# A change to a kernel

A Trainium2 kernel in raw Bass. Each change is traced through the code before it is run; then its result is given, and at the end why.

## The inputs

The reference program's inputs, by name, type and shape:

~~~text
x: float32 [50000, 96]
src: int32 [50000]
dst: int32 [50000]
edge_attr_32: float32 [50000, 32]
L0_gnn_W: float32 [96, 96]
L0_gnn_b: float32 [96]
L1_gnn_W1_msg: float32 [96, 96]
L1_gnn_W1_edge: float32 [32, 96]
L1_gnn_W1_root: float32 [96, 96]
L1_gnn_b1: float32 [96]
L1_gnn_W2_msg: float32 [96, 96]
L1_gnn_W2_edge: float32 [32, 96]
L1_gnn_W2_root: float32 [96, 96]
L1_gnn_b2: float32 [96]
L2_gnn_W: float32 [96, 96]
L2_gnn_b: float32 [96]
L3_gnn_W: float32 [96, 96]
L3_gnn_att_src: float32 [96]
L3_gnn_att_dst: float32 [96]
L3_gnn_bias: float32 [96]
~~~

## The kernel

This version passes the check below. Parts that the changes do not touch are left out, as marked.

~~~python
import numpy as np
import concourse.bass as bass
from concourse import mybir
from contextlib import ExitStack
F32 = mybir.dt.float32
I32 = mybir.dt.int32
F16 = mybir.dt.float16
ALU = mybir.AluOpType
ACT = mybir.ActivationFunctionType
D = 96
DE = 32
Q = 8
# ... lines 13 to 15 left out
LATE = 43
# ... lines 17 to 54 left out
NL = len(STARTS) - 2
# ... lines 56 to 81 left out
def due(step, late):
    return [step] if 0 <= step < NL else [NL] if step == NL + late else []
# ... lines 84 to 154 left out
        k.before = sb("before", [128, 128])
# ... lines 156 to 171 left out
        k.through = sb("through", [D, 128])
# ... lines 173 to 408 left out
def entry(nc, k, stage, x, dst_before, starts, xs):
# ... lines 410 to 418 left out
    with ctx:
# ... lines 420 to 438 left out
        after = sb("after", [128, 128])
# ... lines 440 to 449 left out
        spare = k.O[:, HELD_BACK * Q:LATE * Q, :].rearrange("p a b -> p (a b)")
        turned_hi = k.O[:, LATE * Q:K, :].rearrange("p a b -> p (a b)")[:, 0:TILES * 64].bitcast(F16)
# ... lines 452 to 512 left out
        def _(pool):
# ... lines 514 to 517 left out
            for c in range(LATE):
# ... lines 519 to 730 left out
def layer0(nc, k, stage, old, x, xraw, xs, hist, t1, r1, W0, b0, Wm, Wr, b):
    SLOTS = 4
    HALF = Q // 2
    ctx = ExitStack()
    with ctx:
# ... lines 736 to 762 left out
        placed = [k.sem(f"l0_placed{c}") for c in range(LATE, NCH + 1)]
# ... lines 764 to 766 left out
        chained = sem("chained")
# ... lines 768 to 784 left out
        LAST = NL + 2
        block = ctx.enter_context(nc.Block())
        @block.sync
        def _(sp):
# ... lines 789 to 795 left out
            def load_raw(c):
                s = c % SLOTS
                if c >= SLOTS:
                    sp.wait_ge(turned_s, fours(c - SLOTS + 1))
                    sp.wait_ge(counted, c - SLOTS + 1)
                    sp.wait_ge(chained, c - SLOTS + 2)
# ... lines 802 to 805 left out
            for t in range(LAST + 1):
                if t >= 2 and t + 2 < RAW:
                    load_raw(t + 2)
                if t < NCH - 1:
                    sp.wait_ge(chained, t + 1)
# ... lines 811 to 820 left out
        def _(pool):
            for c in range(LATE, NCH + 1):
                for q in range(tiles(c)):
                    at = cols(c).start + q
                    pool.indirect_dma_start(k.O[:, at, :], None, x,
                                            bass.IndirectOffsetOnAxis(k.nidx[:, at:at + 1], 0))\
                        .then_inc(placed[c - LATE], 16)
            for c in range(RAW, NL):
                s = c % SLOTS
                if SLOTS <= c < NCH:
                    pool.wait_ge(turned_s, fours(c - SLOTS + 1))
                    pool.wait_ge(counted, c - SLOTS + 1)
                    pool.wait_ge(chained, c - SLOTS + 2)
# ... lines 834 to 844 left out
        def _(dve):
# ... lines 846 to 848 left out
            def chain(c):
# ... lines 850 to 867 left out
                done.then_inc(chained, 1)
            def close():
# ... lines 870 to 872 left out
                dve.tensor_tensor(F[:, 0, 0:ROW], F[:, 0, 0:ROW], sums, ALU.add).then_inc(chained, 1)
            def join(c):
                u, n, v = c % 2, width(c), inv[:, c % 4, 0:width(c)]
                block = STARTS[c] // Q if c < NL else NCH
                if c == NL or STARTS[c] % Q == 0:
                    if block < LATE:
                        early = k.early_placed
                        dve.wait_ge(early[block % len(early)], 128 * (block // len(early)) + 16 * tiles(block))
                    else:
                        dve.wait_ge(placed[block - LATE], 16 * tiles(block))
                    for q in range(0, tiles(block), 2):
                        a, n2 = cols(block).start + q, min(2, tiles(block) - q)
                        dve.tensor_tensor(k.O[:, a:a + n2, :], k.O[:, a:a + n2, :],
                                          b0r[:, :].unsqueeze(1).to_broadcast([128, n2, D]), ALU.add)
                dve.wait_ge(counted, c + 1)
                dve.reciprocal(v, v)
                dve.drain()
                if c < NL:
                    dve.tensor_tensor(v, v, k.lastok[:, span(c)], ALU.mult)
                    dve.drain()
                dve.wait_ge(mixed, c + 1)
                for q in range(n):
                    at = STARTS[c] + q
                    last = dve.scalar_tensor_tensor(k.O[:, at, :], N[:, q, 0:D], inv[:, c % 4, q:q + 1],
                                                    k.O[:, at, :], ALU.mult, ALU.add)
                last.then_inc(joined, 1)
                dve.drain()
                norm_stats(dve, lambda q: k.O[:, STARTS[c] + q, :], n, st, mv, u, measured)
            def factors(c):
                u, n = c % 2, width(c)
                dve.wait_ge(rooted, c + 1)
                dve.reciprocal(rstd[:, u, 0:n], rstd[:, u, 0:n])
                dve.drain()
                norm_shift(dve, mv, rstd, shift, u, n, factored)
            for t in range(LAST + 1):
                if t < NCH:
                    chain(t)
                if 1 <= t < NL + 2:
                    join(t - 1)
                    factors(t - 1)
# ... lines 913 to 922 left out
        def _(act):
            def count(c):
                act.wait_ge(chained, c + 1)
# ... lines 926 to 928 left out
            def root(c):
                u, n = c % 2, width(c)
                act.wait_ge(measured, c + 1)
                act.activation(rstd[:, u, 0:n], mv[:, u, 0:n, 1], ACT.Sqrt, bias=k.eps[:, :]).then_inc(rooted, 1)
            def apply(c):
                act.wait_ge(factored, c + 1)
                own = lambda q: k.O[:, STARTS[c] + q, :]
                norm_apply(act, own, own, rstd, shift, c % 2, width(c)).then_inc(normed, 1)
# ... lines 937 to 957 left out
            for t in range(LAST + 1):
# ... lines 959 to 965 left out
                if 1 <= t < NL + 2:
                    root(t - 1)
                    apply(t - 1)
# ... lines 969 to 971 left out
        def _(pe):
# ... lines 973 to 979 left out
            def turn_s(c, i):
                pe.wait_ge(chained, c + 1)
# ... lines 982 to 1000 left out
            for t in range(LAST + 1):
                if t == NCH:
                    pe.wait_ge(chained, NL)
# ... lines 1004 to 1014 left out
def layer1(nc, k, stage, old, name, table, root_rows, hist, edge_k, We, to, node):
    first = name == "a"
    SLOTS = 4
    HELD = 3
    ctx = ExitStack()
    with ctx:
# ... lines 1021 to 1029 left out
        R = sb("R", [128, HELD, Q, D])
# ... lines 1031 to 1061 left out
        chained = sem("chained")
# ... lines 1063 to 1075 left out
        LAST = NL + 1
        block = ctx.enter_context(nc.Block())
        @block.sync
        def _(sp):
# ... lines 1080 to 1104 left out
            def keep(h):
                sp.wait_ge(chained, h + 1)
                sp.dma_start(sums_of(hist, h), tile(h)).then_inc(kept[STARTS[h] // Q % SLOTS], 16)
            load(0)
            for t in range(LAST + 1):
# ... lines 1110 to 1122 left out
        def _(pool):
            for c in range(NL):
                s = c % SLOTS
                if SLOTS <= c < NCH:
                    pool.wait_ge(joined, c - SLOTS + 1)
                    pool.wait_ge(chained, c - SLOTS + 2)
# ... lines 1129 to 1139 left out
        def _(dve):
# ... lines 1141 to 1144 left out
            def chain(c):
# ... lines 1146 to 1165 left out
                done.then_inc(chained, 1)
# ... lines 1167 to 1178 left out
            def join(c):
                n, s = width(c), c % HELD
                r = R[:, s, 0:n, :]
                dve.wait_ge(rows_in[s], 16 * (c // HELD + 1))
                dve.drain()
                if c < NL:
                    for q in range(n):
                        at = STARTS[c] + q
                        last = dve.scalar_tensor_tensor(R[:, s, q, :], tile(c)[:, q, :], k.lastok[:, at:at + 1],
                                                        R[:, s, q, :], ALU.mult, ALU.add)
                else:
                    last = dve.tensor_tensor(r, F[:, :, :], r, ALU.add)
                dve.drain()
                if first:
                    for q in range(n):
                        last = dve.scalar_tensor_tensor(r[:, q, :], r[:, q, :], LEAK, r[:, q, :], ALU.mult, ALU.max)
                    last.then_inc(joined, 1)
                else:
                    dve.scalar_tensor_tensor(leaked[:, 0:n, :], r, LEAK, r, ALU.mult, ALU.max).then_inc(joined, 1)
                    dve.drain()
                    dve.tensor_tensor(k.O[:, span(c), :], k.O[:, span(c), :], leaked[:, 0:n, :], ALU.add)
                    dve.drain()
                    norm_stats(dve, lambda q: k.O[:, STARTS[c] + q, :], n, st, mv, c % 2, measured)
            def factors(c):
                dve.wait_ge(rooted, c + 1)
                norm_shift(dve, mv, rstd, shift, c % 2, width(c), factored)
# ... lines 1205 to 1209 left out
            for t in range(LAST + 1):
# ... lines 1211 to 1215 left out
                if not first and t >= 1:
                    factors(t - 1)
# ... lines 1218 to 1221 left out
                if t < NL + 1:
                    join(t)
# ... lines 1224 to 1229 left out
        def _(act):
# ... lines 1231 to 1245 left out
            def root(c):
                u, n = c % 2, width(c)
                act.wait_ge(measured, c + 1)
                act.activation(lg[:, u, 0:n], mv[:, u, 0:n, 1], ACT.Ln, bias=k.eps[:, :])
                act.drain()
                act.activation(rstd[:, u, 0:n], lg[:, u, 0:n], ACT.Exp, scale=-0.5).then_inc(rooted, 1)
            def apply(c):
                u, n = c % 2, width(c)
                act.wait_ge(factored, c + 1)
                own = lambda q: k.O[:, STARTS[c] + q, :]
                norm_apply(act, own, own, rstd, shift, u, n).then_inc(normed, 1)
                act.drain()
                if c >= 1:
                    act.wait_ge(weighted, c)
                act.activation(m[:, 0:n, :], k.O[:, span(c), :], ACT.Relu).then_inc(relued, 1)
                act.drain()
                if c >= 2:
                    act.wait_ge(stored[u], 16 * (c // 2))
                act.activation(t_out[:, u, 0:n, 0:D], m[:, 0:n, :], ACT.Exp, bias=k.msg_eps[:, :]).then_inc(exped, 1)
            for t in range(LAST + 1):
# ... lines 1266 to 1270 left out
                elif t >= 1:
                    root(t - 1)
                    apply(t - 1)
        @block.tensor
        def _(pe):
            pe.wait_ge(weights, 64 if first else 16)
            pe.wait_ge(ready, 1)
            def edges(c):
# ... lines 1279 to 1281 left out
                else:
                    if WAYS <= c < NCH:
                        pe.wait_ge(chained, c - WAYS + 1)
# ... lines 1285 to 1296 left out
            def close():
                pe.wait_ge(chained, NL)
# ... lines 1299 to 1304 left out
                    pe.wait_ge(copied, c)
                turn(pe, psT, lambda q: R[:, c % HELD, q, :], width(c), k.ident).then_inc(turned, 1)
            def multiply(c):
                pe.wait_ge(copied, c + 1)
                if c >= 1:
                    pe.wait_ge(taken_r, c)
                for q in range(width(c)):
                    last = pe.matmul(P[:, q, 0:2 * D], xT[:, q * 128:(q + 1) * 128], w[:, :], start=True, stop=True)
                last.then_inc(multiplied, 1)
            edges(0)
            for t in range(LAST + 1):
                if first and t >= 1:
                    multiply(t - 1)
                for c in entering(t + 1):
                    edges(c)
                if t == NL:
                    close()
                if first and t < NL + 1:
                    turn_rows(t)
def layer2(nc, k, stage, old, table, hist, t4, Wg, bg, Wa, att, ba):
    SLOTS = 3
    W2 = 2 * D
    ctx = ExitStack()
    with ctx:
        def sb(name, shape, dt=F32):
            return ctx.enter_context(nc.sbuf_tensor("l2_" + name, shape, dt))
        def ps(name, banks):
            return ctx.enter_context(nc.psum_tensor("l2_" + name, [128, banks * 512], F32))
        def sem(name):
            return stage.sem("l2_" + name)
        wg = sb("wg", [D + 1, D])
        w4 = sb("w4", [D + 1, D + 2])
        waT = sb("waT", [D, D])
        att_in = sb("att_in", [D, 2])
        G = sb("G", [128, SLOTS, Q, W2])
        F = sb("F", [128, 1, W2])
        inv = sb("inv", [128, 2, Q, D])
        vT = sb("vT", [D + 1, Q * 128])
        xT = sb("xT", [D + 1, Q * 128])
        st = sb("st", [128, Q, 6])
        mv = sb("mv", [128, 2, Q, 2])
        lg = sb("lg", [128, 2, Q])
        rstd = sb("rstd", [128, 2, Q])
        shift = sb("shift", [128, 2, Q])
        t_out = sb("t_out", [128, 2, Q, D + 2])
        carry = sb("carry", [128, W2])
        psT, psX, psN, psP = ps("psT", 2), ps("psX", 2), ps("psN", 2), ps("psP", 2)
        N = psN[:, :].rearrange("p (q d) -> p q d", q=Q)
        W4 = D + 2
        PACK = 5
        P0 = psP[:, 0:PACK * W4].rearrange("p (q d) -> p q d", q=PACK)
        P1 = psP[:, 512:512 + (Q - PACK) * W4].rearrange("p (q d) -> p q d", q=Q - PACK)
        sums = psT[:, 512:512 + W2]
        def parts(n):
            return [(0, min(n, PACK), P0)] + ([(PACK, n, P1)] if n > PACK else [])
        weights = sem("weights")
        ready = sem("ready")
        set_up = sem("set_up")
        widened = sem("widened")
        gathered = Landed(k, "l2", SLOTS)
        kept = [sem(f"kept{s}") for s in range(SLOTS)]
        headed = k.sem("l2_headed")
        chained = sem("chained")
        carried = sem("carried")
        copied = sem("copied")
        inverted = sem("inverted")
        joined = sem("joined")
        turned_v = sem("turned_v")
        copied_v = sem("copied_v")
        mixed = sem("mixed")
        added = sem("added")
        measured = sem("measured")
        rooted = sem("rooted")
        factored = sem("factored")
        normed = sem("normed")
        turned_x = sem("turned_x")
        copied_x = sem("copied_x")
        multiplied = sem("multiplied")
        taken = sem("taken")
        taken_own = sem("taken_own")
# ... lines 1385 to 1391 stand in the diff
            clear(sp, old.sems)
            sp.dma_start(wg[0:D, :], Wg).then_inc(weights, 16)
            sp.dma_start(wg[D:D + 1, :], bg).then_inc(weights, 16)
            sp.dma_start(w4[0:D, 0:D], Wa).then_inc(weights, 16)
            sp.dma_start(att_in[:, :], att).then_inc(weights, 16)
            sp.wait_ge(ready, 1)
            sp.dma_start(w4[D:D + 1, 0:D], ba).then_inc(weights, 16)
            for t in range(LAST + 1):
# ... lines 1400 to 1406 stand in the diff
            for u in range(2):
                sp.wait_ge(stored[u], 16 * rounds(NL + 1, u, 2))
        @block.gpsimd
        def _(pool):
            for c in range(NL):
# ... lines 1412 to 1417 stand in the diff
                    pool.indirect_dma_start(tile(c)[:, q, :], None, table,
                                            bass.IndirectOffsetOnAxis(k.src[:, at:at + 1], 0))\
                        .then_inc(gathered.of(c), 16)
            for s in range(SLOTS):
                pool.wait_ge(kept[s], 16 * kept_before(s, SLOTS))
            pool.indirect_dma_start(F[:, 0, :], None, hist, bass.IndirectOffsetOnAxis(k.hrow[:, 0:1], 0))\
                .then_inc(headed, 16)
        @block.vector
        def _(dve):
            dve.memset(w4[D:D + 1, :], 0.0).then_inc(ready, 1)
            dve.memset(vT[D:D + 1, :], 1.0)
            dve.memset(xT[D:D + 1, :], 1.0).then_inc(ready, 1)
            dve.wait_ge(set_up, 1)
            dve.tensor_copy(waT[:, :], psT[0:D, 0:D]).then_inc(widened, 1)
            dve.wait_ge(set_up, 2)
            dve.tensor_copy(w4[0:D, D:D + 2], psX[0:D, 0:2]).then_inc(widened, 1)
            def chain(c):
                S = tile(c)
                dve.wait_ge(gathered.of(c), gathered.by(c))
                dve.drain()
                for q in range(width(c)):
                    at = STARTS[c] + q
                    if at:
                        before = S[:, q - 1, :] if q else tile(c - 1)[:, width(c - 1) - 1, :]
                        done = dve.scalar_tensor_tensor(S[:, q, :], before, k.cont[:, at:at + 1], S[:, q, :],
                                                        ALU.mult, ALU.add)
                        if q < width(c) - 1:
                            dve.drain()
                done.then_inc(chained, 1)
            def close():
                dve.wait_ge(carried, 1)
                dve.tensor_copy(carry[:, :], sums).then_inc(copied, 1)
                dve.wait_ge(headed, 16)
                select_head(dve, k, F, tile, W2)
                dve.tensor_tensor(F[:, 0, :], F[:, 0, :], carry[:, :], ALU.add).then_inc(chained, 1)
            def join(c):
                u, n = c % 2, width(c)
                v = inv[:, u, 0:n, :]
                dve.wait_ge(inverted, c + 1)
                dve.tensor_tensor(v, v, tile(c)[:, :, D:W2], ALU.mult)
                dve.drain()
                if c < NL:
                    for q in range(n):
                        at = STARTS[c] + q
                        last = dve.scalar_tensor_tensor(inv[:, u, q, :], inv[:, u, q, :], k.lastok[:, at:at + 1],
                                                        k.O[:, at, :], ALU.mult, ALU.add)
                else:
                    last = dve.tensor_tensor(v, v, k.O[:, span(c), :], ALU.add)
                last.then_inc(joined, 1)
            def measure(c):
                u, n = c % 2, width(c)
                dve.wait_ge(mixed, c + 1)
                dve.tensor_tensor(k.O[:, span(c), :], k.O[:, span(c), :], N[:, 0:n, 0:D], ALU.add).then_inc(added, 1)
                dve.drain()
                norm_stats(dve, lambda q: k.O[:, STARTS[c] + q, :], n, st, mv, u, measured)
            def factors(c):
                dve.wait_ge(rooted, c + 1)
                norm_shift(dve, mv, rstd, shift, c % 2, width(c), factored)
            def take_own(c):
# ... lines 1477 to 1493 stand in the diff
            def invert(c):
                u, n = c % 2, width(c)
                v = inv[:, u, 0:n, :]
                act.wait_ge(chained, c + 1)
                if c >= 2:
                    act.wait_ge(turned_v, c - 1)
                act.activation(v, tile(c)[:, :, 0:D], ACT.Ln)
                act.drain()
                act.activation(v, v, ACT.Exp, scale=-1.0).then_inc(inverted, 1)
            def copy_v(c):
                act.wait_ge(turned_v, c + 1)
                if c >= 1:
                    act.wait_ge(mixed, c)
                act.activation(vT[0:D, 0:width(c) * 128], psT[0:D, 0:width(c) * 128], ACT.Copy).then_inc(copied_v, 1)
            def root(c):
                u, n = c % 2, width(c)
                act.wait_ge(measured, c + 1)
                act.activation(lg[:, u, 0:n], mv[:, u, 0:n, 1], ACT.Ln, bias=k.eps[:, :])
                act.drain()
                act.activation(rstd[:, u, 0:n], lg[:, u, 0:n], ACT.Exp, scale=-0.5).then_inc(rooted, 1)
            def apply(c):
                act.wait_ge(factored, c + 1)
                own = lambda q: k.O[:, STARTS[c] + q, :]
                norm_apply(act, own, own, rstd, shift, c % 2, width(c)).then_inc(normed, 1)
            def copy_x(c):
                act.wait_ge(turned_x, c + 1)
                if c >= 1:
                    act.wait_ge(multiplied, c)
                act.activation(xT[0:D, 0:width(c) * 128], psX[0:D, 0:width(c) * 128], ACT.Copy).then_inc(copied_x, 1)
            def take(c):
                u, n = c % 2, width(c)
                act.wait_ge(multiplied, c + 1)
                if c >= 2:
                    act.wait_ge(stored[u], 16 * (c // 2))
                    act.wait_ge(taken_own, c - 1)
                for a, z, P in parts(n):
                    last = act.activation(t_out[:, u, a:z, :], P[:, 0:z - a, :], ACT.Copy)
                last.then_inc(taken, 1)
# ... lines 1532 to 1549 stand in the diff
            pe.wait_ge(ready, 2)
            pe.transpose(psT[0:D, 0:D], w4[0:D, 0:D], k.ident[0:D, 0:D]).then_inc(set_up, 1)
            pe.wait_ge(widened, 1)
            pe.matmul(psX[0:D, 0:2], waT[:, :], att_in[:, :], start=True, stop=True).then_inc(set_up, 1)
            pe.wait_ge(widened, 2)
            def turn_v(c):
                pe.wait_ge(joined, c + 1)
                if c >= 1:
                    pe.wait_ge(copied_v, c)
                turn(pe, psT, lambda q: inv[:, c % 2, q, :], width(c), k.ident).then_inc(turned_v, 1)
            def mix(c):
                pe.wait_ge(copied_v, c + 1)
                if c >= 1:
                    pe.wait_ge(added, c)
                for q in range(width(c)):
                    last = pe.matmul(N[:, q, 0:D], vT[:, q * 128:(q + 1) * 128], wg[:, :], start=True, stop=True)
                last.then_inc(mixed, 1)
            def turn_x(c):
                pe.wait_ge(normed, c + 1)
                if c >= 1:
                    pe.wait_ge(copied_x, c)
                turn(pe, psX, lambda q: k.O[:, STARTS[c] + q, :], width(c), k.ident).then_inc(turned_x, 1)
            def multiply(c):
                pe.wait_ge(copied_x, c + 1)
                if c >= 1:
                    pe.wait_ge(taken, c)
                for a, z, P in parts(width(c)):
                    for q in range(a, z):
                        last = pe.matmul(P[:, q - a, :], xT[:, q * 128:(q + 1) * 128], w4[:, :],
# ... lines 1579 to 1591 stand in the diff
                    pe.matmul(sums, k.carry_from[:, :], tile(NL - 1)[:, width(NL - 1) - 1, :], start=True, stop=True)\
                      .then_inc(carried, 1)
def layer3(nc, k, stage, t4, hist, out):
    SLOTS = 4
    W3 = D + 1
    SCORE, TOP = D, D + 1
    ctx = ExitStack()
    with ctx:
        def sb(name, shape, dt=F32):
            return ctx.enter_context(nc.sbuf_tensor("l3_" + name, shape, dt))
        def ps(name):
            return ctx.enter_context(nc.psum_tensor("l3_" + name, [128, 512], F32))
        def sem(name):
            return stage.sem("l3_" + name)
        G = sb("G", [128, SLOTS, Q, YW])
        F = sb("F", [128, 1, YW])
        H = sb("H", [128, 2, Q, YW])
        own_score = sb("own_score", [128, K + 1])
        to_score = sb("to_score", [128, K])
        not_last = sb("not_last", [128, K])
        top = sb("top", [128, K + 1])
        fixed = sb("fixed", [128, 1])
        start = sb("start", [128, 1])
        e = sb("e", [128, Q])
        dd = sb("dd", [128, 2, 4, Q])
        ex = sb("ex", [128, 2, 4, Q])
        mx = sb("mx", [128, 2, Q])
        share = sb("share", [128, 2, 2, Q])
        total = sb("total", [128, Q])
        ones = sb("ones", [128, 128])
        masked = sb("masked", [128, 128])
        diag = sb("diag", [128, 128])
        X = sb("X", [128, 128])
        XT = sb("XT", [128, 128])
        fixed_top = sb("fixed_top", [128, 4])
        e_out = sb("e_out", [128, 3, Q, D])
        st = sb("st", [128, Q, 6])
        mv = sb("mv", [128, 2, Q, 2])
        rstd = sb("rstd", [128, 2, Q])
        shift = sb("shift", [128, 2, Q])
        psR, psX, psF = ps("psR"), ps("psX"), ps("psF")
        psY = ctx.enter_context(nc.psum_tensor("l3_psY", [128, 1024], F32))
        tanhs = psY[:, :].rearrange("p (q d) -> p q d", q=Q)[:, :, 0:D]
        gathered = Landed(k, "l3", SLOTS)
        kept = [sem(f"kept{s}") for s in range(SLOTS)]
        rows_in = [sem(f"rows_in{u}") for u in range(2)]
        headed = k.sem("l3_headed")
        fixed_ready = sem("fixed_ready")
        started = sem("started")
        scored = sem("scored")
        scaled = sem("scaled")
        exped = sem("exped")
        chained = sem("chained")
        diagonal = sem("diagonal")
        spread_top = sem("spread_top")
        maxed = sem("maxed")
        weighted = sem("weighted")
        turned = sem("turned")
        copied = sem("copied")
        carried = sem("carried")
        weighed = sem("weighed")
        mixed = sem("mixed")
        joined = sem("joined")
        tanhed = sem("tanhed")
        summed = sem("summed")
        measured = sem("measured")
        rooted = sem("rooted")
        factored = sem("factored")
        normed = sem("normed")
        scattered = [k.sem(f"l3_scattered{u}") for u in range(2)]
        tile = lambda c: place(G, c) if c < NL else F[:, :, :]
        LAST = NL + 1
        block = ctx.enter_context(nc.Block())
        @block.sync
        def _(sp):
            for t in range(NL + 2):
                if t < NL + 1:
                    if t >= 2:
                        sp.wait_ge(mixed, t - 1)
                    sp.dma_start(H[:, t % 2, 0:width(t), :], part_of(t4, t)).then_inc(rows_in[t % 2], 16)
                c = t - 1
                if 0 <= c < NCH - 1:
                    sp.wait_ge(chained, c + 1)
                    sp.dma_start(sums_of(hist, c), tile(c)).then_inc(kept[STARTS[c] // Q % SLOTS], 16)
        @block.gpsimd
        def _(pool):
            def gather(c):
                s = c % SLOTS
                if SLOTS <= c < NCH:
                    pool.wait_ge(joined, c - SLOTS + 1)
                    pool.wait_ge(chained, c - SLOTS + 2)
# ... lines 1683 to 1711 left out
        def _(dve):
# ... lines 1713 to 1756 left out
            def chain(c):
# ... lines 1758 to 1765 left out
                done.then_inc(chained, 1)
# ... lines 1767 to 1784 left out
            def close():
# ... lines 1786 to 1789 left out
                dve.scalar_tensor_tensor(F[:, 0, 0:W3], F[:, 0, 0:W3], diag[:, 0:1], psF[:, 0:W3],
                                         ALU.mult, ALU.add).then_inc(chained, 1)
# ... lines 1792 to 1804 left out
            def join(c):
                u, n = c % 2, width(c)
                dve.wait_ge(mixed, c + 1)
                for q in range(n):
                    last = dve.scalar_tensor_tensor(e_out[:, c % 3, q, :], tile(c)[:, q, 0:D], share[:, u, 0, q:q + 1],
                                                    e_out[:, c % 3, q, :], ALU.mult, ALU.add)
                last.then_inc(joined, 1)
            def measure(c):
                u, n = c % 2, width(c)
                dve.wait_ge(tanhed, c + 1)
                dve.tensor_tensor(e_out[:, c % 3, 0:n, :], tanhs[:, 0:n, :], k.O[:, span(c), :], ALU.add)\
                   .then_inc(summed, 1)
                dve.drain()
                norm_stats(dve, lambda q: e_out[:, c % 3, q, :], n, st, mv, u, measured)
            def factors(c):
                u, n = c % 2, width(c)
                dve.wait_ge(rooted, c + 1)
                dve.reciprocal(rstd[:, u, 0:n], rstd[:, u, 0:n])
                dve.drain()
                norm_shift(dve, mv, rstd, shift, u, n, factored)
            for t in range(LAST + 1):
                if t < NL:
                    score(t)
                if t >= 1:
                    measure(t - 1)
                    factors(t - 1)
# ... lines 1831 to 1835 left out
                if t < NL + 1:
                    weigh(t)
                    join(t)
        @block.scalar
        def _(act):
# ... lines 1841 to 1874 left out
            def root(c):
                u, n = c % 2, width(c)
                act.wait_ge(measured, c + 1)
                act.activation(rstd[:, u, 0:n], mv[:, u, 0:n, 1], ACT.Sqrt, bias=k.eps[:, :]).then_inc(rooted, 1)
            def apply(c):
                u, n = c % 2, width(c)
                act.wait_ge(factored, c + 1)
                norm_apply(act, lambda q: e_out[:, c % 3, q, :], lambda q: k.O[:, STARTS[c] + q, :], rstd, shift, u, n)\
                    .then_inc(normed, 1)
            for t in range(LAST + 1):
                if t < NL:
                    exps(t)
                if t >= 1:
                    root(t - 1)
                    apply(t - 1)
# ... lines 1890 to 1895 left out
        def _(pe):
# ... lines 1897 to 1903 left out
            pe.wait_ge(chained, NL)
# ... lines 1905 to 1938 left out
~~~

## The check

Each version is built for the chip and then run in the instruction-level simulator with its race detector on. The run must end, and the outputs must be finite and agree with the reference within bounds. A version can fail by a data race, a semaphore race, a deadlock, NaN or inf, wrong values, a read of memory that it has not written, or a refusal by the build. The simulator fills memory that was never written with NaN and refuses most reads of bytes that still belong to an earlier tile.

## Change 1, to the kernel above

~~~diff
--- before.py
+++ after.py
@@ -1385,7 +1385,7 @@
         stored = [sem(f"stored{u}") for u in range(2)]
         tile = lambda c: place(G, c) if c < NL else F[:, :, :]
         LATE = 0
-        LAST = NL + LATE + 6
+        LAST = NL + LATE + 5
         block = ctx.enter_context(nc.Block())
         @block.sync
         def _(sp):
@@ -1400,7 +1400,7 @@
                 if t < NCH - 1:
                     sp.wait_ge(chained, t + 1)
                     sp.dma_start(sums_of(hist, t), tile(t)).then_inc(kept[t % SLOTS], 16)
-                for c in due(t - 6, LATE):
+                for c in due(t - 5, LATE):
                     u, n = c % 2, width(c)
                     sp.wait_ge(taken, c + 1)
                     sp.dma_start(part_of(t4, c), t_out[:, u, 0:n, :]).then_inc(stored[u], 16)
@@ -1412,6 +1412,7 @@
                 s = c % SLOTS
                 if SLOTS <= c < NCH:
                     pool.wait_ge(joined, c - SLOTS + 1)
+                    pool.wait_ge(chained, c - SLOTS + 2)
                     pool.wait_ge(kept[s], 16 * (c // SLOTS))
                 for q in range(width(c)):
                     at = STARTS[c] + q
@@ -1477,17 +1478,17 @@
                 dve.wait_ge(taken, c + 1)
                 dve.tensor_copy(k.own[:, span(c), :], t_out[:, c % 2, 0:width(c), D:D + 2]).then_inc(taken_own, 1)
             for t in range(LAST + 1):
-                for c in due(t - 4, LATE):
-                    factors(c)
-                for c in due(t - 3, LATE):
-                    measure(c)
                 for c in entering(t):
                     chain(c)
-                for c in due(t - 1, LATE):
-                    join(c)
+                for c in due(t - 2, LATE):
+                    measure(c)
                 if t == NL:
                     close()
-                for c in due(t - 6, LATE):
+                for c in due(t, LATE):
+                    join(c)
+                for c in due(t - 2, LATE):
+                    factors(c)
+                for c in due(t - 5, LATE):
                     take_own(c)
         @block.scalar
         def _(act):
@@ -1532,18 +1533,18 @@
             act.preload_act_table_set("natural_log_exp_and_others")
             act.wait_ge(ready, 2)
             for t in range(LAST + 1):
-                for c in due(t - 2, LATE):
+                for c in due(t - 1, LATE):
                     copy_v(c)
-                for c in due(t - 6, LATE):
+                for c in due(t - 5, LATE):
                     take(c)
-                for c in due(t - 5, LATE):
+                for c in due(t - 4, LATE):
                     copy_x(c)
-                for c in due(t - 4, LATE):
-                    apply(c)
-                for c in due(t - 3, LATE):
-                    root(c)
                 for c in due(t, LATE):
                     invert(c)
+                for c in due(t - 3, LATE):
+                    apply(c)
+                for c in due(t - 2, LATE):
+                    root(c)
         @block.tensor
         def _(pe):
             pe.wait_ge(weights, 80)
@@ -1579,13 +1580,13 @@
                                          start=True, stop=True)
                 last.then_inc(multiplied, 1)
             for t in range(LAST + 1):
-                for c in due(t - 2, LATE):
+                for c in due(t - 1, LATE):
                     mix(c)
-                for c in due(t - 5, LATE):
+                for c in due(t - 4, LATE):
                     multiply(c)
-                for c in due(t - 4, LATE):
+                for c in due(t - 3, LATE):
                     turn_x(c)
-                for c in due(t - 1, LATE):
+                for c in due(t, LATE):
                     turn_v(c)
                 if t == NCH:
                     pe.wait_ge(chained, NL)
~~~

### Trace

1. The hunks in order.
 - `LAST` in layer2 goes from `NL + LATE + 6` to `+ 5`.
 - sync: the store of `t_out` moves from `due(t - 6)` to `due(t - 5)`; touches `taken`, `stored`, `t4`.
 - pool: new `pool.wait_ge(chained, c - SLOTS + 2)` before a gather into `G`.
 - vector: per step now chain(t), measure(t-2), close, join(t), factors(t-2), take_own(t-5).
 - scalar: now copy_v(t-1), take(t-5), copy_x(t-4), invert(t), apply(t-3), root(t-2).
 - tensor: now mix(t-1), multiply(t-4), turn_x(t-3), turn_v(t), then the `t == NCH` carry into `sums` (psT bank 1).

2. `LAST`: the latest stage runs at offset 5. With `LATE = 0`, `due(NL)` returns `[NL]`, reached at t = NL+5. Every chunk 0..NL gets every stage, and the final `stored` totals are met.

3. Does the pool wait block? Gather 3 waits for `joined` 1, `chained` 2 and `kept[0]` 16. These come from join(0), chain(1) and the DMA at sync step 0. chain(1) needs gather 1, which has no wait. Gather 10 needs join(7) and chain(8), both before chain(10). It is needed, because join(t) now precedes chain(t+1), which reads `tile(c - 1)[:, width(c - 1) - 1, :]`; the line orders that read before the overwrite.

4. First trips for deadlock. Step 0: chain(0), invert(0) on `chained` 1, join(0) on `inverted` 1, turn_v(0) on `joined` 1. Step 1: copy_v(0), then mix(0). join(1) needs invert(1), whose queue predecessor copy_v(0) needs only turn_v(0). Step 2: measure(0) needs mix(0) from tensor step 1; then join(2), then factors(0) on root(0), which follows invert(2), already released by chain(2). No cycle.

5. Middle trip t = 20. Scalar: copy_v(19) needs mix(18) and turn_v(19), both tensor step 19; take(15) needs multiply(15), step 19; copy_x(16) needs turn_x(16), step 19; invert(20) needs chain(20); apply(17) needs factors(17), vector step 19; root(18) needs measure(18), early in vector step 20. Tensor: mix(19) needs `added` 19 from measure(18); multiply(16) needs copy_x(16) and take(15); turn_x(17) needs apply(17); turn_v(20) needs join(20), which waits only invert(20). Each wait points to an earlier step or earlier place in this step.

6. The end: turn_v(NCH) now precedes the carry on tensor. Should NCH equal NL, turn_v(NL) would need join(NL), invert(NL), close and `carried`, which is issued after it: a cycle. The definitions of NCH and STARTS are left out. But `SLOTS <= c < NCH` inside `range(NL)`, and `STARTS[c] % Q == 0` with `STARTS[c] // Q`, indicate a split final block and NL > NCH. Then turn_v(NCH) needs an ordinary join, and close at NL follows the carry. For NL = NCH+1, close follows measure(NL-2), whose mix is at tensor step NCH before the carry. `entering` is also left out; entry of each piece by step NCH and before its own join is enough.

7. Does `sums` collide with psT transposes? It occupies bank 1, columns 512 to 703. Any turn_v(NCH) result wider than four tiles would reach it. In the version before, turn_v(NCH) follows the carry and could overwrite `sums` before close copied it, so its pass points to narrow pieces. The full chunk NCH-2 has been copied: turn_v(NCH) waits `copied_v` NCH. With narrow pieces, scalar stays in bank 0 and close reads bank 1.

8. Two-deep buffers. invert(c) waits `turned_v` c-1, so `inv[u]` of c-2 has been transposed. measure(c) rewrites `mv[u]` after factors(c-2), which waited `rooted`. factors(c) rewrites `shift[u]` after `rooted` c+1, and root(c) sits behind apply(c-2) and apply(c-1) on strict FIFO scalar. take(c) waits `stored[u]` and `taken_own`.

9. Same-engine read after write, which the Trainium skill says the vector pipeline flush does not make safe: join(t) reads what chain(t) wrote. The chain's increment goes through invert to `dve.wait_ge(inverted, c + 1)`, and inner links drain. factors(c) reads `mv` after measured, root, `rooted`. chain(t+1) begins with a drain.

10. PSUM: mix waits `added`, turn_x `copied_x`, multiply `taken`; all precede each overwrite. No operand or shape changes.

11. No failure was found. The riskiest access is the gather into a slot still read by the next chain, closed by `pool.wait_ge(chained, c - SLOTS + 2)`. The remaining doubt is NL against NCH at the carry. The forecast is a pass.

Verdict before the run: it passes the check (chance of passing: 81 in 100).

### Result

The version passed the check. It also gave the right result on a Trainium2 chip.

## Why change 1 passed

A near version failed with a data race:

~~~text
RaceCondition: Single-core race (core 0)
WRITE(l2_G) without proper synchronization with prior op READ(l2_G) which is DVE instruction #6202, but this WRITE is only synchronized with DVE instructions through #6201. The current op is SDMA packets on SWDGE queue 0 (qPoolDynamic) engines 0,1,2,3,4,5,6,7,8,9,10,11,12,13,14,15 (#1600 on engine 0).
[cut]
~~~

From that version to this one:

~~~diff
--- before.py
+++ after.py
@@ -1413,4 +1413,5 @@
                 if SLOTS <= c < NCH:
                     pool.wait_ge(joined, c - SLOTS + 1)
+                    pool.wait_ge(chained, c - SLOTS + 2)
                     pool.wait_ge(kept[s], 16 * (c // SLOTS))
                 for q in range(width(c)):
~~~

The deciding change is on the vector queue. `join` moves from `due(t - 1, LATE)` to `due(t, LATE)`, so join(c - 3) now precedes chain(c - 2). That chain still reads chunk c - 3's last row, through `tile(c - 1)[:, width(c - 1) - 1, :]` with c taken as c - 2. With `SLOTS = 3`, gather c overwrites that slot.

`pool.wait_ge(joined, c - SLOTS + 1)` covers the vector queue's work only through join(c - 3). `kept[s]` covers only the store of chunk c - 3, which waits for chain(c - 3). The added `pool.wait_ge(chained, c - SLOTS + 2)` reaches chain(c - 2). For gather 3 it asks for `chained` 2, that is chain(1).

In the kernel before the change, join(c - 3) ran after chain(c - 2) in the same step, so `joined` alone covered the read.

The near version lacks only this line. Its message names a SWDGE write of `l2_G`, ordered with the vector engine through #6201 but not with the read #6202. Likely #6202 is chain(c - 2)'s read of the previous tile's last row; the message prints neither opcode nor chunk.

The rule comes from the code and the message: an overwrite of a slot must be ordered after its last reader. The chip run also gave the right result.

The trace in hindsight. Step 3 decided it: it ties the new wait to join now preceding the next chain and to the read of the previous tile's last row, and the near version's race bears this out. Its numbers recount: gather 3 needs `joined` 1, `chained` 2, `kept[0]` 16, and gather 10 needs join(7) and chain(8).

Steps 6 and 7 rest on left-out lines: NL against NCH, the contents of `entering`, and the width of the last pieces. The pass settles that no cycle arises at the carry and that `sums` is not spoiled with these constants. It does not show the values of NL and NCH themselves.

To carry over. When a consumer whose semaphore frees a ring slot is moved ahead of another reader of that slot, list every remaining reader, including a chain that reads the previous slot's last row, and check that the refill waits for the last of them.
